# A change to a kernel

A Trainium2 kernel in raw Bass. Each change is traced through the code before it is run; then its result is given, and at the end why.

## The inputs

The reference program's inputs, by name, type and shape:

~~~text
x: float32 [12500, 64]
src: int32 [212500]
dst: int32 [212500]
edge_type_4: int32 [212500]
edge_weight: float32 [212500]
L0_gnn_W: float32 [4, 64, 64]
L0_gnn_b: float32 [4, 64]
L0_gnn_w_ih: float32 [192, 64]
L0_gnn_w_hh: float32 [192, 64]
L0_gnn_b_ih: float32 [192]
L0_gnn_b_hh: float32 [192]
L1_gnn_W1a: float32 [64, 128]
L1_gnn_b1a: float32 [128]
L1_gnn_W1b: float32 [128, 128]
L1_gnn_b1b: float32 [128]
L1_gnn_W2a: float32 [128, 128]
L1_gnn_b2a: float32 [128]
L1_gnn_W2b: float32 [128, 64]
L1_gnn_b2b: float32 [64]
L2_gnn_W: float32 [64, 64]
L2_gnn_b: float32 [64]
L2_gnn_gamma: float32 [64]
L2_gnn_beta: float32 [64]
L3_gnn_W_self: float32 [64, 64]
L3_gnn_b_self: float32 [64]
L3_gnn_W_neigh: float32 [64, 64]
L3_gnn_b_neigh: float32 [64]
~~~

## The kernel

This version passes the check below. Parts that the changes do not touch are left out, as marked.

~~~python
import concourse.bass as bass
from concourse import mybir
from contextlib import ExitStack
N = 12500
H = 64
E = 212500
K = 4
HID = 128
P = 128
NT = -(-N // P)
NP = NT * P
LAST = N - (NT - 1) * P
# ... lines 13 to 36 left out
G_TILES = 6
GROUPS = -(-NT // G_TILES)
SLOTS = 5
NS = 96
SB, NI = 4, 24
# ... lines 42 to 49 stand in the diff
IDX, DL, DK, LO, W0, W1, W2, PEN, CLS, DT = range(REC)
STILE, TYPE = IDX, DK
# ... lines 52 to 57 stand in the diff
CHUNK = NS // G_TILES
PAIRS = CHUNK // 2
EIGHT = 8
OCTS = CHUNK // EIGHT
AHEAD_G = 8
GSTEPS = GROUPS * G_TILES
ECOLS = 1664
EPAD = P * ECOLS
NCLS = K * NS
WPAIRS = NT // 2
FOLD = 24
P_GIN1, P_GIN2A, P_GIN2B, P_GCN, P_SAGE = 4, 5, 6, 7, 8
# ... lines 70 to 76 left out
def build(nc, x, src, dst, edge_type, edge_weight, g_W, g_b, g_w_ih, g_w_hh, g_b_ih, g_b_hh,
          W1a, b1a, W1b, b1b, W2a, b2a, W2b, b2b, gcn_W, gcn_b, gamma, beta,
          W_self, b_self, W_neigh, b_neigh, out):
    fp32, bf16, i32, i16 = mybir.dt.float32, mybir.dt.bfloat16, mybir.dt.int32, mybir.dt.int16
    fp8 = mybir.dt.float8e4
    ALU, ACT, AX = mybir.AluOpType, mybir.ActivationFunctionType, mybir.AxisListType
    ds = bass.ds
    table = [nc.dram_tensor(f"node_rows{p}", [NP, 3 * H], bf16) for p in range(NPASS)]
# ... lines 85 to 91 stand in the diff
    top = ExitStack()
    def sb(name, shape, dt):
        return top.enter_context(nc.sbuf_tensor(name, shape, dt))
    def sem(name):
        return top.enter_context(nc.semaphore(name))
    xs = sb("xs", [P, NT, H], fp32)
    hs = sb("hs", [P, NT, H], fp32)
    rows_now = sb("rows_now", [P, NT, 3 * H], bf16)
# ... lines 100 to 106 left out
        def take(self, n, dt):
            size = {bf16: 2, i16: 2, fp8: 1}.get(dt, 4)
            self.at = -(-self.at // 32) * 32
            a = self.at // size
            self.at += n * size
            assert self.at <= self.size, (self.at, self.size)
            return self.views[dt][:, a:a + n]
# ... lines 114 to 118 left out
        c.at = 2 * SB * RUN * n
# ... lines 120 to 131 left out
    c.at = max(c.at, joined_end)
# ... lines 133 to 135 left out
    loh_at = [c.take(LB * K * P, bf16) for _ in range(2)]
    ring = c.take(3 * LB * CW, bf16).rearrange("p (s f) -> p s f", f=CW)
# ... lines 138 to 144 stand in the diff
    c = Carver(hs_flat, 4 * NT * H)
    src_l, dst_l, type_l = [c.take(ECOLS, i32) for _ in range(3)]
# ... lines 147 to 156 left out
    QC = ECOLS // 4
    rec_stage = [c.take(QC * REC, fp32).rearrange("p (n f) -> p n f", f=REC) for _ in range(2)]
# ... lines 159 to 186 stand in the diff
    left_base = c.take(2, fp32)
    XC = 14
# ... lines 189 to 191 left out
    lane_hot = [prod[:, a * WC * P:(a + 1) * WC * P].rearrange("p (n c) -> p n c", c=P) for a in range(2)]
    prods = prod.rearrange("p (n c) -> p n c", c=NCLS)
    counts = sb("counts", [P, NT, K + 1], fp32)
# ... lines 195 to 197 left out
    tile_col = sb("tile_col", [P, 2], fp32)
# ... lines 199 to 207 left out
    eye_bf = sb("eye_bf", [P, P], bf16)
# ... lines 209 to 259 left out
    agg_sb = sb("agg_sb", [P, K * H], fp32)
    state = [sb(f"state{i}", [P, P], fp32) for i in range(2)]
    turned = sb("turned", [P, 3 * P], fp32)
    gate = sb("gate", [P, 2 * H], fp32)
    cand = sb("cand", [P, H], fp32)
    cand_t = sb("cand_t", [P, H], fp32)
    delta = sb("delta", [P, H], fp32)
# ... lines 267 to 272 stand in the diff
    stage = sb("stage", [P, 3, 2, 3 * H], bf16)
    out_rows = stage[:, :, 0, 0:2 * H].bitcast(fp32)
# ... lines 275 to 282 left out
    ps_agg = [top.enter_context(nc.psum_tensor(f"ps_agg{i}", [P, 1024], fp32)) for i in range(2)]
    ps_pair = [top.enter_context(nc.psum_tensor(f"ps_pair{i}", [P, 512], fp32)) for i in range(2)]
# ... lines 285 to 317 left out
    sums_picked = [sem(f"sums_picked{i}") for i in range(2)]
# ... lines 319 to 324 stand in the diff
    left_copied = sem("left_copied")
    recs_mended = sem("recs_mended")
# ... lines 327 to 344 left out
    pool_ran = sem("pool_ran")
    sp_ran = sem("sp_ran")
# ... lines 347 to 365 left out
    sum_taken = sem("sum_taken")
# ... lines 367 to 427 left out
    QTR = [slice(a * QC, (a + 1) * QC) for a in range(4)]
# ... lines 429 to 437 left out
    class At:
# ... lines 439 to 442 left out
        def d(self, more=0):
            return self.i * 6 + (self.jj + more)
        def tiles(self, more=0):
            return self.i * 6 + (self.base + more)
        def slot3(self, more=0):
            return (self.base + more) % 3
        def uses3(self, more=0):
            return self.i * 2 + (self.base + more) // 3
        def slot6(self, more=0):
            return (self.base + more) % 6
        def uses6(self, more=0):
            return self.i + (self.base + more) // 6
        def half(self, more=0):
            return (self.base + more) % 2
# ... lines 457 to 464 left out
        def three(self, more=0):
            return (self.base + more) % 3
        def backs(self, more=0):
            return self.i * 2 + (self.base + more) // 3 + 1
        def two(self, more=0):
# ... lines 470 to 475 left out
        def steps(self, more=0):
            return self.i * 6 + (self.n + more)
        def pairs(self, more=0):
# ... lines 479 to 483 left out
        def buf(self, more=0):
            return (self.n + more) % 3
        def uses(self, more=0):
# ... lines 487 to 491 left out
        def chunk(self, more=0):
            return (self.n + more) % G_TILES
        def group(self, more=0):
# ... lines 495 to 507 left out
    def next_chunk(at):
        ahead = at.jj + AHEAD_G - GSTEPS
# ... lines 510 to 542 left out
    def _(sp):
        def load_x():
            sp.dma_start(xs[:, 0:NT - 1, :], x[0:(NT - 1) * P, :].rearrange("(d p) f -> p d f", p=P)
                         ).then_inc(x_loaded, 16)
            sp.dma_start(xs[0:LAST, NT - 1, :], x[(NT - 1) * P:N, :]).then_inc(x_loaded, 16)
        sp.wait_ge(pads_set, 1)
        for t, to in ((dst, dst_l), (src, src_l), (edge_type, type_l), (edge_weight, w_l)):
# ... lines 550 to 566 left out
        sp.wait_ge(pads_stored, 16)
        sp.wait_ge(start_ready, 1)
# ... lines 569 to 575 stand in the diff
        def store_grid(q):
            sp.wait_ge(grid_copied, q * 2 + 2)
            sp.sem_inc(sp_ran, 1)
# ... lines 579 to 584 stand in the diff
        def load_back(q):
            sp.wait_ge(grid_stored, q * 16 + 16)
            sp.sem_inc(sp_ran, 1)
# ... lines 588 to 594 left out
        def store_hot(g):
            sp.wait_ge(src_hot_made, g + 1)
            sp.sem_inc(sp_ran, 1)
            sp.dma_start(src_onehots.ap()[ds(g * P, P), :], oh_all_words
                         ).then_inc(src_hot_stored, 16)
# ... lines 600 to 605 stand in the diff
            store_grid(q)
            if not (known and q == 0):
# ... lines 608 to 621 left out
        sp.wait_ge(lo_used, WPAIRS - 1)
# ... lines 623 to 626 left out
        sp.wait_ge(left_stored, 16 * WPAIRS)
# ... lines 628 to 630 left out
        sp.sem_inc(setup_done, 1)
# ... lines 632 to 635 left out
        def load_weights(at, more):
            n = (at.jj + more) % 3
            v = W0 - DL
            sp.dma_start(grec[n][0:ROWS], grid_vals.ap()[ds(at.d(more) * GM, GM), :]
# ... lines 640 to 645 stand in the diff
            j, g = (at.jj + more) % G_TILES, at.i + (at.jj + more) // G_TILES
            if j == 0:
                for b in range(2):
                    sp.wait_ge(raw_written[b], at.i * 48 + (51 * at.p + 3 * ((at.jj + more) // G_TILES) + 3) * 16)
                    sp.sem_inc(sp_ran, 1)
            if at.joined():
                if not (isinstance(at.i, int) and at.base + more < 3):
                    sp.wait_ge(rows_used, at.tiles(more - 2))
                    sp.sem_inc(sp_ran, 1)
# ... lines 655 to 662 left out
        def store_rows(at):
# ... lines 664 to 667 left out
            sp.sem_inc(sp_ran, 1)
# ... lines 669 to 704 left out
        def one_pass(p):
            sp.wait_ge(tile_summed, NT * p + CREDIT_T)
            if p == P_SAGE:
                sp.wait_ge(ch_lo, NCH)
                sp.dma_start(rows_of(p), rows_now[:, :, :]).then_inc(sage_written, 16)
# ... lines 710 to 730 left out
            long_loop(sp, p, 3, one_tile)
            store_rows(At(p, NT - 3))
            store_rows(At(p, NT - 2))
            if p < P_GCN:
                sp.wait_ge(tile_summed, NT * p + CREDIT_T + 6 * CHUNK)
                reload(p, 5)
            store_rows(At(p, NT - 1))
            if p < P_GCN:
                sp.wait_ge(tile_summed, NT * (p + 1) + CREDIT_T)
                reload(p, 6)
            for x3 in range(3):
                sp.wait_ge(stored[x3], stored_before(p + 1, x3))
        for x3 in range(3):
            sp.sem_inc(stored[x3], STORE_KEPT)
# ... lines 745 to 750 left out
    def _(pool):
# ... lines 752 to 765 left out
        g.memset(pad_recs[:, :, DT:DT + 1], float(NT + 1)).then_inc(pads_set, 1)
# ... lines 767 to 786 left out
        pool.sem_inc(pool_ran, 1)
        pool.wait_ge(dst_stored, 16)
        pool.sem_inc(pool_ran, 1)
# ... lines 790 to 795 stand in the diff
            pool.sem_inc(pool_ran, 1)
            pool.wait_ge(tile_summed, at.tiles(CREDIT_T - 2))
            pool.sem_inc(pool_ran, 1)
# ... lines 799 to 807 left out
        for p in range(NPASS):
            if p == P_SAGE:
                rest_of = squares.rearrange("p (d f) -> p d f", f=H)
                pool.wait_ge(bn_scale, 1)
                for a in range(NCH):
                    hc = hs[:, a * CH:(a + 1) * CH, :]
                    g.tensor_tensor(hc, hc, bn_gamma[:, :].rearrange("p (o f) -> p o f", o=1)
                                    .to_broadcast([P, CH, H]), ALU.mult).then_inc(ch_scaled, 1)
                for a in range(NCH + 1):
# ... lines 817 to 821 left out
                    if a >= 1:
                        pool.wait_ge(ch_mid, a)
                        at = slice((a - 1) * CH, a * CH)
                        g.tensor_tensor(rows_now[:, at, 2 * H:3 * H], rest_of[:, at, :], rows_now[:, at, H:2 * H],
                                        ALU.subtract).then_inc(ch_lo, 1)
# ... lines 827 to 835 left out
    def _(pe):
        mm, turn = nc.tensor.matmul, nc.tensor.transpose
# ... lines 838 to 865 left out
        mm(ps_pair[0][0:K, 0:3 * H], bias_k[:, :], ihT[:, :], start=True, stop=True).then_inc(products_made, 1)
# ... lines 867 to 869 left out
        def place_pair(q, first):
# ... lines 871 to 884 left out
            mm(ps_pair[0][:, P + 2:P + 6], ones_b[:, :], row_total, start=True, stop=True).then_inc(base_summed, 1)
# ... lines 886 to 888 left out
            for t in range(2):
                for n in range(WC):
                    last = mm(ps_agg[t][0:GM, 512:512 + NCLS], grid_now[:, t, n, :, :].rearrange("p v u -> p (v u)"),
# ... lines 892 to 902 stand in the diff
        with pe.Fori(1, WPAIRS) as q:
# ... lines 904 to 907 left out
        def general_sums(at):
            p, acc = at.p, ps_agg[at.half()]
# ... lines 910 to 918 left out
            with pe.If(0 < full):
                pe.wait_ge(pair_copied, (step_of(at) if has_step(at) else Step(GSTEPS * (p + 1))).pairs())
                pe.sem_inc(pe_ran, 1)
                with pe.Fori(0, tiles_in_group(at)) as j:
                    lo = pe.value_load(full_lo[0:1, ds(g * G_TILES + j, 1)], min_val=0, max_val=EBATCH)
                    hi = pe.value_load(full_hi[0:1, ds(g * G_TILES + j, 1)], min_val=0, max_val=EBATCH)
                    with pe.If(lo < hi):
                        clear(True)
                        with pe.Fori(lo, hi):
                            pe.reg_add(answers, answers, 1)
                            pe.wait_ge(general_dve, answers)
                            mm(ps_pair[1][:, 0:P], spread, eye_bf[:, :], start=True, stop=True).then_inc(general_pe, 1)
# ... lines 931 to 977 left out
        def grid(at, lo, hi):
            p, acc = at.p, ps_agg[at.half()]
            if lo == 0:
                pe.wait_ge(doh_made, at.tiles(1))
                if at.joined():
                    pe.wait_ge(parts_made, at.tiles(1))
# ... lines 984 to 1000 left out
        def left_over_batch(at, b):
            p, u, acc = at.p, at.slot3(), ps_agg[at.half()]
            if b == 0:
                pe.wait_ge(loh_made, at.tiles(1))
                pe.wait_ge(rows_gathered[u], at.uses3(3) * (16 * LB))
            end = b == LB - 1
            ohs = loh_at[at.half()]
            if p < P_SAGE:
                for k in range(K if p < P_GIN1 else 1):
                    hot = ohs[:, (b * K + k) * P:(b * K + k + 1) * P] if p < P_GIN1 else ohs[:, b * P:(b + 1) * P]
                    for x in range(3):
# ... lines 1012 to 1023 stand in the diff
                              ring[:, u * LB + b, 0:3 * H], start=False, stop=end and a == 2)
            if end:
                last.then_inc(tile_summed, 1)
        def turn_sums(at):
            p = at.p
            pe.wait_ge(sum_taken, at.tiles(1))
# ... lines 1030 to 1069 left out
        def second_product(at):
# ... lines 1071 to 1083 left out
            mm(ps_turn[:, 2 * P:2 * P + n], ones_f[0:1, :], bias, start=False, stop=True).then_inc(mlp_summed, 1)
        def one_tile(at):
            first = isinstance(at.i, int) and at.jj == 0
# ... lines 1087 to 1094 left out
            if at.p < P_SAGE:
# ... lines 1096 to 1102 left out
                left_over_batch(at, 0)
                left_over_batch(at, 1)
# ... lines 1105 to 1114 stand in the diff
            grid(at, 4, 8)
            if prev is not None:
# ... lines 1117 to 1126 left out
            left_over_batch(at, 1)
            sum_pair(6)
# ... lines 1129 to 1135 stand in the diff
                cols, part = CH * H, CH * H // 2
                for a in range(NCH):
# ... lines 1138 to 1158 left out
            end = At(p, NT - 1)
# ... lines 1160 to 1169 left out
    def _(act):
        a_ = nc.scalar.activation
        act.wait_ge(pads_set, 2)
        for to, frm in weight_pieces:
# ... lines 1174 to 1180 left out
        for n in range(NT // XC):
            at = slice(n * XC, (n + 1) * XC)
            a_(rows_now[:, at, 0:H], xs[:, at, :], ACT.Copy).then_inc(x_high, 1)
        def x_middle(n):
            at = slice(n * XC, (n + 1) * XC)
            act.wait_ge(x_rest, n + 1)
            a_(rows_now[:, at, H:2 * H], x_left[n % 2], ACT.Copy).then_inc(x_mid, 1)
        def copy_ranks(q):
            for t in range(2):
                act.wait_ge(rank_summed[t], q + 1)
                a_(before[t], ps_agg[t][:, 0:NCLS], ACT.Copy).then_inc(rank_copied[t], 1)
        def copy_slots(q, first):
            if not first:
                act.wait_ge(grid_stored, q * 16)
                act.sem_inc(act_ran, 1)
            for t in range(2):
                act.wait_ge(grid_placed[t], q + 1)
                a_(grid_out[0:GM, t, :], ps_agg[t][0:GM, 512:512 + NCLS], ACT.Copy).then_inc(grid_copied, 1)
            if not first:
                act.wait_ge(left_stored, q * 16)
# ... lines 1201 to 1207 stand in the diff
                x_middle(n)
            copy_ranks(u)
            copy_slots(u, u == 0)
        act.wait_ge(x_low, NT // XC)
        act.dma_start(rows_of(0), rows_now[:, :, :]).then_inc(first_stored, 16)
# ... lines 1213 to 1216 left out
        def copy_pair(s, m):
# ... lines 1218 to 1220 left out
            if s.joined():
                a_(raw_f[s.raw()][0:ROWS, 2 * m:2 * m + 2, :, :],
                   ps_oct[s.bank(m)][0:ROWS, :].rearrange("p (i b f) -> p i b f", i=2, b=SB),
                   ACT.Copy).then_inc(pair_copied, 1)
                return
            a_(raw[s.raw()][0:ROWS, m // 2, 2 * (m % 2):2 * (m % 2) + 2, 0:3 * H],
               ps_pair[m % 2][0:ROWS, 0:6 * H].rearrange("p (b f) -> p b f", b=2), ACT.Copy).then_inc(pair_copied, 1)
        def move_out(s):
            act.wait_ge(pair_copied, s.pairs(OCTS if s.joined() else PAIRS))
            act.sem_inc(act_ran, 1)
# ... lines 1231 to 1281 left out
        def high(at):
# ... lines 1283 to 1285 left out
            to, frm, _ = parts(at)
# ... lines 1287 to 1293 left out
        def middle(at):
# ... lines 1295 to 1297 left out
            to, _, frm = parts(at)
            act.wait_ge(rest_made, at.i * 6 + lo_before(p) + at.jj + 1)
            a_(to[:, :, H:2 * H], frm, ACT.Copy).then_inc(mid_made, 1)
        def one_tile(at):
            first = isinstance(at.i, int) and at.jj == 0
# ... lines 1303 to 1334 left out
        for p in range(NPASS):
# ... lines 1336 to 1369 left out
            end, normed = At(p, NT - 1), p in (3, P_GIN2B, P_SAGE)
# ... lines 1371 to 1387 left out
    def _(dve):
# ... lines 1389 to 1396 left out
        v.tensor_copy(dst_f, dst_l).then_inc(dst_made, 1)
# ... lines 1398 to 1400 left out
        def record_part(n):
            at, rec = QTR[n], rec_stage[n % 2]
            def word(f):
                return rec[:, :, f]
# ... lines 1405 to 1407 left out
            v.tensor_scalar(s_i, src_l[:, at], 7, None, ALU.arith_shift_right)
            v.tensor_scalar(lo_i, src_l[:, at], P - 1, None, ALU.bitwise_and)
# ... lines 1410 to 1415 stand in the diff
            v.tensor_scalar(word(DL), dl_i, 1.0, None, ALU.add)
            v.tensor_scalar(word(LO), lo_i, 1.0, None, ALU.add)
# ... lines 1418 to 1426 stand in the diff
            v.tensor_copy(w_bf[1], w_rest)
            v.tensor_tensor(pos_b, pos_a, type_l[:, at], ALU.add)
            dve.drain()
            v.tensor_copy(word(W1), w_bf[1])
# ... lines 1431 to 1436 stand in the diff
            cols = to[:, :].rearrange("j (p a) -> j a p", a=ECOLS // P)
# ... lines 1438 to 1442 left out
        v.tensor_scalar(key_f, key_f, float(KEY0), None, ALU.subtract).then_inc(key_made, 1)
# ... lines 1444 to 1447 left out
        v.tensor_copy(row_i[0:NT + 1, :], ps_pair[1][0:NT + 1, 0:1]).then_inc(row_index, 1)
# ... lines 1449 to 1457 left out
        v.scalar_tensor_tensor(out=start_f[0:NT + 1, :], in0=row_f[0:NT + 1, :], scalar=float(ECOLS),
                               in1=start_f[0:NT + 1, :], op0=ALU.mult, op1=ALU.add).then_inc(start_made, 1)
        record_part(3)
        dve.wait_ge(start_turned, 1)
        v.tensor_copy(start_i[:, :], ps_pair[1][0:1, P:P + NT + 1]).then_inc(start_ready, 1)
# ... lines 1463 to 1480 left out
        def x_rest_of(n):
# ... lines 1482 to 1484 left out
            v.tensor_tensor(x_left[n % 2], xs[:, at, :], rows_now[:, at, 0:H], ALU.subtract).then_inc(x_rest, 1)
        def x_low_of(n):
            at = slice(n * XC, (n + 1) * XC)
            dve.wait_ge(x_mid, n + 1)
            v.tensor_tensor(rows_now[:, at, 2 * H:3 * H], x_left[n % 2], rows_now[:, at, H:2 * H], ALU.subtract
                            ).then_inc(x_low, 1)
# ... lines 1491 to 1501 stand in the diff
            dve.drain()
# ... lines 1503 to 1508 left out
            def rank_in_lower(t):
                dve.wait_ge(rank_copied[t], q + 1)
                v.tensor_tensor(prods, hot[t], before[t].rearrange("p (o c) -> p o c", o=1)
                                .to_broadcast([P, WC, NCLS]), ALU.mult).then_inc(sums_picked[t], 1)
            for t in range(2):
                if not first:
                    dve.wait_ge(grid_placed[t], q)
                    dve.sem_inc(dve_ran, 1)
                one_hots(hot[t], NCLS, key_i, t).then_inc(hot_made[t], 1)
            if not first:
                mend_left(q - 1)
                for t in range(2):
                    dve.wait_ge(left_placed[t], q)
                dve.sem_inc(dve_ran, 1)
# ... lines 1523 to 1533 left out
            for t in range(2):
                dve.wait_ge(rank_folded[t], q + 1)
                v.tensor_reduce(out=rank[:, t, :], in_=(ps_turn, ps_gate)[t][:, 0:WC * FOLD]
                                .rearrange("p (n c) -> p n c", c=FOLD), axis=AX.X, op=ALU.add)
# ... lines 1538 to 1545 stand in the diff
            for t in range(2):
                v.tensor_tensor_scan(out=left_sum[:, t, :], data0=ones_f[:, 0:WC], data1=left[:, t, :], initial=0.0,
                                     op0=ALU.mult, op1=ALU.add)
            dve.drain()
            v.tensor_copy(row_total[:, 0:2], left_sum[:, :, WC - 1])
# ... lines 1551 to 1568 stand in the diff
            v.tensor_copy(left_base, ps_pair[0][:, P:P + 2])
            v.tensor_scalar(over_col[:, :], ps_pair[0][:, P + 2:P + 4], float(LEFT), None, ALU.is_gt)
            v.tensor_scalar(wide_col[:, :], ps_pair[0][:, P + 4:P + 6], float(WIN), None, ALU.is_ge)
# ... lines 1572 to 1578 stand in the diff
            v.tensor_scalar(batch_i, spare_i, 7, None, ALU.arith_shift_right)
# ... lines 1580 to 1586 stand in the diff
            at_place(batch)
# ... lines 1588 to 1597 stand in the diff
            dve.drain()
        def mend_left(q):
# ... lines 1600 to 1612 stand in the diff
                dve.wait_ge(src_hot_stored, waits)
            dve.sem_inc(dve_ran, 1)
# ... lines 1615 to 1672 left out
        def tile(t, at):
            return t[:, ds(at.d(), 1), :].rearrange("p o f -> p (o f)")
# ... lines 1675 to 1678 left out
        def twice(columns, rows, n):
            return columns.rearrange("p (g o) -> p g o", o=1).to_broadcast([rows, n, 2])
        def halves(hots, n):
            return hots.rearrange("p (g h o) -> p g h o", g=n, o=2)
        def make_grid(at, more):
# ... lines 1684 to 1687 left out
            if at.p == P_SAGE:
                n, ws = (at.jj + more) % 3, edge_ws[at.half(more)][0:ROWS]
# ... lines 1690 to 1697 left out
        def make_left(at, more):
            rec, ws, hots = lrec[at.slot6(more)], left_ws[at.half(more)], loh_at[at.half(more)]
            dve.wait_ge(lrec_landed[at.slot6(more)], at.uses6(more + 6) * 16)
            if at.p < P_GIN1:
                for b in range(LB):
                    last = v.tensor_scalar(hots[:, b * K * P:(b + 1) * K * P], iota512[:, :],
                                           rec[:, b, 2:3], None, ALU.is_equal)
                last.then_inc(loh_made, 1)
# ... lines 1706 to 1712 stand in the diff
            last = v.tensor_tensor(to[plain], numbers(P, LB), spread(ws[:, 3, :], P, LB), ALU.is_equal)
# ... lines 1714 to 1726 left out
                            ).then_inc(parts_made, 1)
        def take_state(at):
# ... lines 1729 to 1745 stand in the diff
                    v.tensor_tensor(agg_sb[:, :], agg_sb[:, :], more[:, 0:K * H], ALU.add)
                    if p == 0:
                        n = tile(counts, at)[:, 1:K + 1]
                        v.tensor_tensor(n, n, more[:, K * H:EXTRA], ALU.add)
                    dve.drain()
                last = v.tensor_copy(state[at.half()][:, H:H + K + 1], tile(counts, at))
# ... lines 1752 to 1761 stand in the diff
                if p == P_SAGE:
                    dve.drain()
                    last = v.tensor_scalar(to, to, inv_n[:, ds(at.d(), 1)], None, ALU.mult)
            last.then_inc(sum_taken, 1)
# ... lines 1766 to 1770 left out
        def normalize(at):
# ... lines 1772 to 1786 left out
            if p == P_GIN2B:
                v.tensor_scalar(row[:, 0:H], to, rsqrt_n[:, ds(at.d(), 1)], None, ALU.mult).then_inc(row_made, 1)
# ... lines 1789 to 1846 left out
        def general_sums(at):
            p, acc = at.p, ps_agg[at.half()]
            g = at.i + at.jj // G_TILES
            lo_hot, spread, msg, hots = general_views(at)
            typed = acc[:, :].rearrange("p (k w) -> p k w", k=K)
# ... lines 1852 to 1855 left out
            with dve.Fori(0, tiles_in_group(at)) as j:
# ... lines 1857 to 1859 left out
                with dve.If(lo < hi):
# ... lines 1861 to 1917 left out
                    if p < P_GIN1:
                        last = v.tensor_reduce(out=extra[:, ds(j, 1), 0:K * H].rearrange("p o (k f) -> p (o k) f", k=K),
                                               in_=typed[:, :, 0:3 * H].rearrange("p k (a f) -> p k f a", a=3),
                                               axis=AX.X, op=ALU.add)
# ... lines 1922 to 1924 left out
                    else:
                        last = v.tensor_reduce(out=extra[:, ds(j, 1), 0:H].rearrange("p o f -> p (o f)"),
                                               in_=acc[:, 0:3 * H].rearrange("p (a f) -> p f a", a=3),
                                               axis=AX.X, op=ALU.add)
# ... lines 1929 to 1931 left out
        def one_tile(at, careful=False):
# ... lines 1933 to 1964 left out
        def bn_and_norm():
# ... lines 1966 to 1981 left out
            v.tensor_reduce(out=var_all[:, :], in_=ps_gate[:, 0:CH * H // 2].rearrange("p (n f) -> p f n", f=H),
                            axis=AX.X, op=ALU.add).then_inc(bn_var_copied, 1)
# ... lines 1984 to 2014 left out
        for p in range(NPASS):
# ... lines 2016 to 2044 left out
            older, end = At(p, NT - 2), At(p, NT - 1)
# ... lines 2046 to 2072 left out
~~~

## The check

Each version is built for the chip and then run in the instruction-level simulator with its race detector on. The run must end, and the outputs must be finite and agree with the reference within bounds. A version can fail by a data race, a semaphore race, a deadlock, NaN or inf, wrong values, a read of memory that it has not written, or a refusal by the build. The simulator fills memory that was never written with NaN and refuses most reads of bytes that still belong to an earlier tile.

## Change 1, to the kernel above

~~~diff
--- before.py
+++ after.py
@@ -42,8 +42,9 @@
 ROWS = SLOTS * NI
 GB = K * SB
 TILE_SLOTS = ROWS * GB
-LB = 5
+LB = 4
 LEFT = LB * P
+RECS = LB + 1
 WC = 18
 WIN = WC * P
 REC = 10
@@ -52,6 +53,7 @@
 GV = W2 - DL + 1
 GM = GV * SLOTS
 LV = W2 + 1
+OWN_W, OWN_N = K, LV
 CW = 3 * H + 2
 RUN = SB * CW
 RUN_F = SB * H
@@ -85,7 +87,7 @@
     edge_recs = nc.dram_tensor("edge_recs", [EPAD + WIN, REC], fp32)
     dst_rows = nc.dram_tensor("dst_rows", [P, ECOLS], fp32)
     grid_vals = nc.dram_tensor("grid_vals", [NT * GM, NCLS], bf16)
-    left_recs = nc.dram_tensor("left_recs", [NT * P, LB * 8], fp32)
+    left_recs = nc.dram_tensor("left_recs", [NT * P, RECS * 8], fp32)
     src_onehots = nc.dram_tensor("src_onehots", [GROUPS * P, NS * P // 2], bf16)
     bounce = nc.dram_tensor("bounce", [GROUPS * ROWS, NI * RUN], bf16)
     bounce_f = nc.dram_tensor("bounce_f", [GROUPS * ROWS, NI * RUN_F], fp32)
@@ -138,7 +140,7 @@
     grec = [c.take(3 * GB, bf16).rearrange("p (a g) -> p a g", a=3) for _ in range(3)]
     edge_ws = [c.take(6 * GB, bf16).rearrange("p (a g) -> p a g", a=3) for _ in range(2)]
     left_ws = [c.take(8 * LB, bf16).rearrange("p (a g) -> p a g", a=4) for _ in range(2)]
-    lrec = [c.take(LB * 8, fp32).rearrange("p (g f) -> p g f", f=8) for _ in range(6)]
+    lrec = [c.take(RECS * 8, fp32).rearrange("p (g f) -> p g f", f=8) for _ in range(6)]
     squares = work[:, 0:NT * H]
     c = Carver(hs_flat, 4 * NT * H)
     doh_three = [c.take(3 * GB * P, bf16) for _ in range(2)]
@@ -159,28 +161,31 @@
     c = Carver(rows_flat.bitcast(fp32), 6 * NT * H)
     pad_recs = c.take(WC * REC, fp32).rearrange("p (n f) -> p n f", f=REC)
     s_i, lo_i, dt_i, dl_i, sb_i = [c.take(QC, i32) for _ in range(5)]
-    below96, cls_f, pos_a, pos_b, w_rest = [c.take(QC, fp32) for _ in range(5)]
+    below96, cls_f, pos_a, pos_b, w_rest, own_f, own_at, other = [c.take(QC, fp32) for _ in range(8)]
     w_bf = [c.take(QC, bf16) for _ in range(2)]
     c = Carver(work[:, :], WORK)
     lo_two = c.take(2 * TILE_SLOTS, bf16)
     oh_all = c.take(NS * P, fp8).rearrange("p (s q) -> p s q", q=P)
     oh_all_words = oh_all.rearrange("p s q -> p (s q)").bitcast(bf16)
     dst_two = c.take(2 * GB, bf16).rearrange("p (t n) -> p t n", t=2)
-    win = [[c.take(WC * REC, fp32).rearrange("p (n f) -> p n f", f=REC) for _ in range(2)] for _ in range(2)]
+    win = [c.take(2 * WC * REC, fp32).rearrange("p (t n f) -> p t n f", t=2, f=REC) for _ in range(2)]
     hot_b = c.take(WC * NCLS, bf16)
     before = c.take(NCLS, bf16), c.take(NCLS, bf16)
     prod = c.take(WC * NCLS, bf16)
     key_i, lane_i = [c.take(4 * WC, i16).rearrange("p (t n o) -> p t n o", t=2, o=2) for _ in range(2)]
     same = c.take(2 * WC * WC, bf16).rearrange("p (t n m) -> p t n m", t=2, m=WC)
     earlier = c.take(WC * WC, bf16).rearrange("p (o n m) -> p o n m", o=1, m=WC)
-    here, key, rank, ahead, left, left_sum, spare_pos, batch = [
-        c.take(2 * WC, fp32).rearrange("p (t n) -> p t n", t=2) for _ in range(8)]
+    here, key, rank, ahead, left, left_sum, spare_pos, batch, own, placed, own_here = [
+        c.take(2 * WC, fp32).rearrange("p (t n) -> p t n", t=2) for _ in range(11)]
+    own_type = c.take(2 * WC * K, fp32).rearrange("p (t n k) -> p t n k", t=2, k=K)
+    own_two = c.take(4, fp32).rearrange("p (t k) -> p t k", t=2)
+    own_one = [c.take(2, fp32) for _ in range(2)]
     spare_i, batch_i = [c.take(2 * WC, i32).rearrange("p (t n) -> p t n", t=2) for _ in range(2)]
     places = c.take(2 * WC * SLOTS, fp32).rearrange("p (t n u) -> p t n u", t=2, u=SLOTS)
     grid_now = c.take(2 * WC * GM, bf16).rearrange("p (t n v u) -> p t n v u", t=2, n=WC, u=SLOTS)
-    left_now = c.take(2 * WC * LB * LV, bf16).rearrange("p (t n b v) -> p t n b v", t=2, n=WC, b=LB)
+    left_now = c.take(2 * WC * RECS * LV, bf16).rearrange("p (t n b v) -> p t n b v", t=2, n=WC, b=RECS)
     grid_out = c.take(2 * NCLS, bf16).rearrange("p (t c) -> p t c", t=2)
-    left_out = c.take(2 * LB * 8, fp32).rearrange("p (t b f) -> p t b f", t=2, b=LB)
+    left_out = c.take(2 * RECS * 8, fp32).rearrange("p (t b f) -> p t b f", t=2, b=RECS)
     room_all = c.take(NT, fp32)
     row_total = c.take(4, bf16)
     span_f = c.take(NT, fp32)[0:1, :]
@@ -267,6 +272,7 @@
     hidT = sb("hidT", [P, P], fp32)
     row = sb("row", [P, HID], fp32)
     y = sb("y", [P, H], fp32)
+    own_x = [delta, cand]
     o = sb("o", [P, H], fp32)
     mlp = sb("mlp", [P, H], fp32)
     left_over = sb("left_over", [P, HID], fp32)
@@ -319,6 +325,9 @@
     rank_folded = [sem(f"rank_folded{i}") for i in range(2)]
     grid_made = sem("grid_made")
     left_made = sem("left_made")
+    own_known = sem("own_known")
+    own_made = sem("own_made")
+    own_mended = sem("own_mended")
     grid_placed = [sem(f"grid_placed{i}") for i in range(2)]
     left_placed = [sem(f"left_placed{i}") for i in range(2)]
     grid_copied = sem("grid_copied")
@@ -569,7 +578,7 @@
         def load_windows(q, par):
             for t in range(2):
                 at = sp.value_load(start_i[0:1, ds(q * 2 + t, 1)], min_val=0, max_val=E)
-                sp.dma_start(win[par][t], edge_recs.ap()[ds(at, WIN), :].rearrange("(p n) f -> p n f", n=WC)
+                sp.dma_start(win[par][:, t, :, :], edge_recs.ap()[ds(at, WIN), :].rearrange("(p n) f -> p n f", n=WC)
                              ).then_inc(win_loaded[par], 16)
         def two_tiles(q):
             return grid_vals.ap()[ds(q * (2 * GM), 2 * GM), :]
@@ -579,6 +588,8 @@
             sp.dma_start(two_tiles(q).rearrange("(t r) c -> r t c", t=2), grid_out[0:GM]).then_inc(grid_stored, 16)
         def store_left(q):
             sp.wait_ge(recs_mended, q + 1)
+            sp.sem_inc(sp_ran, 1)
+            sp.wait_ge(own_mended, q + 1)
             sp.sem_inc(sp_ran, 1)
             sp.dma_start(left_recs.ap()[ds(q * (2 * P), 2 * P), :].rearrange("(t p) n -> p t n", t=2),
                          left_out.rearrange("p t b f -> p t (b f)")).then_inc(left_stored, 16)
@@ -600,6 +611,8 @@
         def windows(i, u, known):
             q = i * 6 + u
             sp.wait_ge(left_made, q + 1)
+            sp.sem_inc(sp_ran, 1)
+            sp.wait_ge(own_made, q + 1)
             sp.sem_inc(sp_ran, 1)
             if not (known and q + 2 >= WPAIRS):
                 load_windows(q + 2, u % 2)
@@ -640,6 +653,9 @@
                          .rearrange("(v u) c -> v (u c)", u=SLOTS)[v:v + 3, :]
                          .rearrange("v (p n) -> p v n", n=GB)).then_inc(grec_landed[n], 16)
         def load_recs(at, more):
+            if not (isinstance(at.i, int) and at.base + more < 6):
+                sp.wait_ge(sum_taken, at.tiles(more - 5))
+                sp.sem_inc(sp_ran, 1)
             sp.dma_start(lrec[at.slot6(more)].rearrange("p n f -> p (n f)"), left_recs.ap()[ds(at.d(more) * P, P), :]
                          ).then_inc(lrec_landed[at.slot6(more)], 16)
         def load_msgs(at, more):
@@ -790,6 +806,43 @@
         pool.indirect_dma_start(out=open_rows[0:NT + 1, :], out_offset=None, in_=dst_rows.ap(),
                                 in_offset=bass.IndirectOffsetOnAxis(ap=row_i[0:NT + 1, 0:1], axis=0)
                                 ).then_inc(open_row_in, 16)
+        def own_fields(q, par):
+            two, to = win[par], left_now[:, :, :, LB, :]
+            pool.wait_ge(own_known, q + 1)
+            pool.sem_inc(pool_ran, 1)
+            g.tensor_scalar(own_here, own, 0.0, None, ALU.is_lt)
+            for k in range(K):
+                g.tensor_scalar(own_type[:, :, :, k], two[:, :, :, TYPE], float(k), None, ALU.is_equal)
+            pool.drain()
+            flags = own_here.rearrange("p t (n o) -> p t n o", o=1)
+            g.tensor_tensor(to[:, :, :, 0:K], own_type, flags.to_broadcast([P, 2, WC, K]), ALU.mult)
+            g.tensor_tensor(to[:, :, :, K:LV], two[:, :, :, W0:W2 + 1], flags.to_broadcast([P, 2, WC, LV - K]), ALU.mult
+                            ).then_inc(own_made, 1)
+        def own_sums(q):
+            to = left_out[:, :, LB, :]
+            pool.wait_ge(left_copied, q * 2 + 2)
+            pool.sem_inc(pool_ran, 1)
+            g.tensor_tensor(to[:, :, 0:LV], to[:, :, 0:LV],
+                            room_all[:, ds(q * 2, 2)].rearrange("p (t o) -> p t o", o=1).to_broadcast([P, 2, LV]), ALU.mult)
+            pool.drain()
+            g.tensor_tensor(own_two, to[:, :, 0:2], to[:, :, 2:4], ALU.add)
+            g.tensor_tensor(own_one[0], to[:, :, K], to[:, :, K + 1], ALU.add)
+            pool.drain()
+            g.tensor_tensor(own_one[1], own_two[:, :, 0], own_two[:, :, 1], ALU.add)
+            g.tensor_tensor(to[:, :, OWN_W], own_one[0], to[:, :, K + 2], ALU.add)
+            pool.drain()
+            g.tensor_scalar(to[:, :, OWN_N], own_one[1], 1.0, None, ALU.add).then_inc(own_mended, 1)
+        def own_pair(q, par):
+            for t in range(2):
+                pool.wait_ge(left_placed[t], q)
+            pool.sem_inc(pool_ran, 1)
+            own_fields(q, par)
+            own_sums(q - 1)
+        own_fields(0, 0)
+        with pool.Fori(0, (WPAIRS - 1) // 2) as h:
+            for par in range(2):
+                own_pair(h * 2 + (par + 1), (par + 1) % 2)
+        own_sums(WPAIRS - 1)
         pool.wait_ge(setup_done, 1)
         def one_tile(at):
             pool.wait_ge(lrec_landed[at.slot6()], at.uses6(6) * 16)
@@ -892,11 +945,12 @@
                               hot[t][:, n, :], start=n == 0, stop=n == WC - 1)
                 last.then_inc(grid_placed[t], 1)
             pe.wait_ge(left_made, q + 1)
+            pe.wait_ge(own_made, q + 1)
             if not first:
                 pe.wait_ge(left_copied, q * 2)
             for t in range(2):
                 for n in range(WC):
-                    last = mm(ps_pair[t][:, 0:LB * LV], lane_hot[t][:, n, :],
+                    last = mm(ps_pair[t][:, 0:RECS * LV], lane_hot[t][:, n, :],
                               left_now[:, t, n, :, :].rearrange("p b v -> p (b v)"), start=n == 0, stop=n == WC - 1)
                 last.then_inc(left_placed[t], 1)
         place_pair(0, True)
@@ -1012,12 +1066,7 @@
                         n = H + (1 if p == 0 and x == 2 else 0)
                         last = mm(acc[:, k * TYPE_W:k * TYPE_W + n], hot,
                                   ring[:, u * LB + b, x * H:x * H + n], start=False,
-                                  stop=end and p < P_GIN1 and k == K - 1 and x == 2)
-                if end and p >= P_GIN1:
-                    for x in range(3):
-                        last = mm(acc[:, 0:H], eye_bf[:, :],
-                                  rows_now[:, ds(at.d(), 1), x * H:(x + 1) * H].rearrange("p o f -> p (o f)"),
-                                  start=False, stop=x == 2)
+                                  stop=end and k == (K if p < P_GIN1 else 1) - 1 and x == 2)
             else:
                 for a in range(3):
                     last = mm(acc[:, 0:3 * H], ohs[:, (a * LB + b) * P:(a * LB + b + 1) * P],
@@ -1105,10 +1154,9 @@
                 if prev is not None and at.p != P_GCN:
                     second_product(prev)
                 left_over_batch(at, 2)
-                left_over_batch(at, 3)
                 if prev is not None and at.p == P_GCN:
                     second_product(prev)
-                left_over_batch(at, 4)
+                left_over_batch(at, 3)
                 return
             grid(at, 0, 4)
             sum_pair(1)
@@ -1129,7 +1177,6 @@
             left_over_batch(at, 2)
             sum_pair(7)
             left_over_batch(at, 3)
-            left_over_batch(at, 4)
         pe.sem_inc(tile_summed, CREDIT_T)
         for p in range(NPASS):
             if p == P_SAGE:
@@ -1201,7 +1248,7 @@
                 act.sem_inc(act_ran, 1)
             for t in range(2):
                 act.wait_ge(left_placed[t], q + 1)
-                a_(left_out[:, t, :, 0:LV], ps_pair[t][:, 0:LB * LV].rearrange("p (b v) -> p b v", b=LB), ACT.Copy
+                a_(left_out[:, t, :, 0:LV], ps_pair[t][:, 0:RECS * LV].rearrange("p (b v) -> p b v", b=RECS), ACT.Copy
                    ).then_inc(left_copied, 1)
         for u in range(6):
             for n in range(2 * u, min(2 * u + 2, NT // XC)):
@@ -1410,6 +1457,7 @@
             v.tensor_scalar(dt_i, dst_l[:, at], 7, None, ALU.arith_shift_right)
             v.tensor_scalar(dl_i, dst_l[:, at], P - 1, None, ALU.bitwise_and)
             v.tensor_copy(w_bf[0], w_l[:, at])
+            v.tensor_tensor(own_f, src_l[:, at], dst_l[:, at], ALU.is_equal)
             dve.drain()
             v.tensor_scalar(word(STILE), s_i, float(NT), None, ALU.subtract)
             v.tensor_copy(word(TYPE), type_l[:, at])
@@ -1418,9 +1466,12 @@
             v.tensor_copy(word(W0), w_bf[0])
             v.tensor_scalar(sb_i, s_i, SB - 1, None, ALU.bitwise_and)
             v.tensor_scalar(below96, s_i, float(NS), None, ALU.is_lt)
-            v.tensor_scalar(word(PEN), s_i, float(NS), 1000.0, ALU.is_ge, ALU.mult)
+            v.scalar_tensor_tensor(out=own_at, in0=dl_i, scalar=float(LEFT), in1=own_f, op0=ALU.add, op1=ALU.mult)
+            v.tensor_scalar(other, own_f, -1000.0, 1000.0, ALU.mult, ALU.add)
             v.tensor_copy(word(DT), dt_i)
             dve.drain()
+            v.scalar_tensor_tensor(out=other, in0=s_i, scalar=float(NS), in1=other, op0=ALU.is_ge, op1=ALU.mult)
+            v.scalar_tensor_tensor(out=below96, in0=own_f, scalar=0.0, in1=below96, op0=ALU.is_equal, op1=ALU.mult)
             v.tensor_tensor(w_rest, w_l[:, at], word(W0), ALU.subtract)
             v.scalar_tensor_tensor(out=pos_a, in0=sb_i, scalar=-0.75, in1=s_i, op0=ALU.mult, op1=ALU.add)
             dve.drain()
@@ -1431,6 +1482,7 @@
             v.tensor_scalar(cls_f, pos_b, float(SB), 1.0, ALU.mult, ALU.add)
             dve.drain()
             v.tensor_tensor(word(CLS), cls_f, below96, ALU.mult)
+            v.tensor_tensor(word(PEN), other, own_at, ALU.subtract)
             v.tensor_tensor(word(W2), w_rest, word(W1), ALU.subtract).then_inc(recs_made, 1)
         def keep_edges(n, to):
             dve.wait_ge(edges_turned, n + 1)
@@ -1491,11 +1543,14 @@
         def rank_pair(q, uses, par, first, spare_work):
             two = win[par]
             dve.wait_ge(win_loaded[par], uses * 32)
-            for t in range(2):
-                v.tensor_scalar(here[:, t, :], two[t][:, :, DT], tile_col[:, t:t + 1], None, ALU.is_equal)
-            dve.drain()
-            for t in range(2):
-                v.tensor_tensor(key[:, t, :], two[t][:, :, CLS], here[:, t, :], ALU.mult)
+            v.tensor_tensor(here, two[:, :, :, DT],
+                            tile_col[:, :].rearrange("p (t o) -> p t o", o=1).to_broadcast([P, 2, WC]), ALU.is_equal)
+            dve.drain()
+            v.tensor_tensor(key, two[:, :, :, CLS], here, ALU.mult)
+            if not first:
+                dve.wait_ge(own_made, q)
+            v.scalar_tensor_tensor(out=own, in0=two[:, :, :, PEN], scalar=0.0, in1=here, op0=ALU.min, op1=ALU.mult
+                                   ).then_inc(own_known, 1)
             dve.drain()
             v.tensor_copy(key_i.rearrange("p t n o -> p (t n) o"),
                           key.rearrange("p t (n o) -> p (t n) o", o=1).to_broadcast([P, 2 * WC, 2]))
@@ -1538,8 +1593,7 @@
             dve.drain()
             v.tensor_tensor(rank, rank, ahead, ALU.add)
             dve.drain()
-            for t in range(2):
-                v.tensor_tensor(key[:, t, :], rank[:, t, :], two[t][:, :, PEN], ALU.add)
+            v.tensor_tensor(key, rank, two[:, :, :, PEN], ALU.add)
             dve.drain()
             v.scalar_tensor_tensor(out=left, in0=key, scalar=float(SLOTS), in1=here, op0=ALU.is_ge, op1=ALU.mult)
             dve.drain()
@@ -1551,18 +1605,20 @@
             v.tensor_reduce(out=wide_col[:, :], in_=here, axis=AX.X, op=ALU.add)
             dve.drain()
             v.tensor_copy(row_total[:, 2:4], wide_col[:, :]).then_inc(totals_made, 1)
-            v.tensor_tensor(spare_pos, left_sum, left, ALU.subtract)
+            v.scalar_tensor_tensor(out=spare_pos, in0=left_sum, scalar=-1.0, in1=left, op0=ALU.add, op1=ALU.mult)
+            v.scalar_tensor_tensor(out=placed, in0=own, scalar=0.0, in1=left, op0=ALU.is_lt, op1=ALU.add)
             def at_place(numbers):
                 v.tensor_tensor(places, numbers.rearrange("p t (n o) -> p t n o", o=1).to_broadcast([P, 2, WC, SLOTS]),
                                 place_row[:, :].rearrange("p (a b u) -> p a b u", a=1, b=1)
                                 .to_broadcast([P, 2, WC, SLOTS]), ALU.is_equal)
             at_place(rank)
             dve.drain()
+            v.tensor_tensor(spare_pos, spare_pos, own, ALU.subtract)
             for t in range(2):
                 last = v.tensor_tensor(grid_now[:, t, :, :, :],
                                        places[:, t, :, :].rearrange("p n (o u) -> p n o u", o=1)
                                        .to_broadcast([P, WC, GV, SLOTS]),
-                                       two[t][:, :, DL:W2 + 1].rearrange("p n (v o) -> p n v o", o=1)
+                                       two[:, t, :, DL:W2 + 1].rearrange("p n (v o) -> p n v o", o=1)
                                        .to_broadcast([P, WC, GV, SLOTS]), ALU.mult)
             last.then_inc(grid_made, 1)
             dve.wait_ge(base_summed, q + 1)
@@ -1572,7 +1628,8 @@
             dve.drain()
             v.tensor_tensor(over_col[:, :], over_col[:, :], wide_col[:, :], ALU.max)
             for t in range(2):
-                v.tensor_scalar(spare_i[:, t, :], spare_pos[:, t, :], left_base[:, t:t + 1], None, ALU.add)
+                v.scalar_tensor_tensor(out=spare_i[:, t, :], in0=left[:, t, :], scalar=left_base[:, t:t + 1],
+                                       in1=spare_pos[:, t, :], op0=ALU.mult, op1=ALU.add)
             dve.drain()
             v.tensor_copy(full_row[:, ds(q * 2, 2)], over_col[0:1, :])
             v.tensor_scalar(room_all[:, ds(q * 2, 2)], over_col[:, :], -1.0, 1.0, ALU.mult, ALU.add)
@@ -1580,7 +1637,7 @@
             v.tensor_scalar(spare_i, spare_i, P - 1, None, ALU.bitwise_and)
             dve.drain()
             v.tensor_copy(batch, batch_i)
-            v.scalar_tensor_tensor(out=spare_pos, in0=spare_i, scalar=1.0, in1=left, op0=ALU.add, op1=ALU.mult)
+            v.scalar_tensor_tensor(out=spare_pos, in0=spare_i, scalar=1.0, in1=placed, op0=ALU.add, op1=ALU.mult)
             dve.drain()
             v.tensor_copy(lane_i.rearrange("p t n o -> p (t n) o"),
                           spare_pos.rearrange("p t (n o) -> p (t n) o", o=1).to_broadcast([P, 2 * WC, 2]))
@@ -1588,10 +1645,10 @@
             dve.drain()
             for t in range(2):
                 one_hots(lane_hot[t], P, lane_i, t)
-                last = v.tensor_tensor(left_now[:, t, :, :, :],
-                                       places[:, t, :, :].rearrange("p n (b o) -> p n b o", o=1)
+                last = v.tensor_tensor(left_now[:, t, :, 0:LB, :],
+                                       places[:, t, :, 0:LB].rearrange("p n (b o) -> p n b o", o=1)
                                        .to_broadcast([P, WC, LB, LV]),
-                                       two[t][:, :, 0:LV].rearrange("p n (o v) -> p n o v", o=1)
+                                       two[:, t, :, 0:LV].rearrange("p n (o v) -> p n o v", o=1)
                                        .to_broadcast([P, WC, LB, LV]), ALU.mult)
             last.then_inc(left_made, 1)
             v.tensor_scalar(tile_col[:, :], tile_col[:, :], 2.0, None, ALU.add)
@@ -1600,13 +1657,14 @@
             dve.wait_ge(left_copied, q * 2 + 2)
             dve.sem_inc(dve_ran, 1)
             for t in range(2):
-                v.tensor_scalar(left_out[:, t, :, DL:TYPE + 1], left_out[:, t, :, DL:TYPE + 1],
+                v.tensor_scalar(left_out[:, t, 0:LB, DL:TYPE + 1], left_out[:, t, 0:LB, DL:TYPE + 1],
                                 room_all[:, ds(q * 2 + t, 1)], None, ALU.mult)
-            v.scalar_tensor_tensor(out=left_out[:, :, :, IDX].bitcast(i32), in0=left_out[:, :, :, LO], scalar=float(NT),
-                                   in1=left_out[:, :, :, STILE], op0=ALU.mult, op1=ALU.add)
-            dve.drain()
-            v.scalar_tensor_tensor(out=left_out[:, :, :, DK], in0=left_out[:, :, :, TYPE], scalar=float(P),
-                                   in1=left_out[:, :, :, DL], op0=ALU.mult, op1=ALU.add).then_inc(recs_mended, 1)
+            out = left_out[:, :, 0:LB, :]
+            v.scalar_tensor_tensor(out=out[:, :, :, IDX].bitcast(i32), in0=out[:, :, :, LO], scalar=float(NT),
+                                   in1=out[:, :, :, STILE], op0=ALU.mult, op1=ALU.add)
+            dve.drain()
+            v.scalar_tensor_tensor(out=out[:, :, :, DK], in0=out[:, :, :, TYPE], scalar=float(P),
+                                   in1=out[:, :, :, DL], op0=ALU.mult, op1=ALU.add).then_inc(recs_mended, 1)
         def src_hot(q, j, waits):
             dve.wait_ge(lo_back, q * 32 + 32)
             if waits is not None:
@@ -1706,7 +1764,7 @@
                 return
             weights = range(3) if at.p == P_SAGE else ()
             for a, f in [(3, DL)] + [(a, W0 + a) for a in weights]:
-                v.tensor_copy(ws[:, a, :].rearrange("p (g o) -> p g o", o=2), twice(rec[:, :, f], P, LB))
+                v.tensor_copy(ws[:, a, :].rearrange("p (g o) -> p g o", o=2), twice(rec[:, 0:LB, f], P, LB))
             dve.drain()
             plain = 3 if at.p == P_SAGE else 0
             to = [halves(hots[:, a * LB * P:(a + 1) * LB * P], LB) for a in range(4)]
@@ -1729,17 +1787,27 @@
             if at.p < P_GIN1:
                 v.tensor_reduce(out=state[at.half()][:, 0:H],
                                 in_=tile(rows_now, at).rearrange("p (a f) -> p f a", a=3), axis=AX.X, op=ALU.add)
-            elif at.p in (P_GIN2B, P_SAGE):
+            elif at.p < P_SAGE:
+                v.tensor_reduce(out=own_x[at.half()][:, :],
+                                in_=tile(rows_now, at).rearrange("p (a f) -> p f a", a=3), axis=AX.X, op=ALU.add)
+            if at.p in (P_GIN2B, P_SAGE):
                 v.tensor_copy(state[at.half()][:, 0:H], tile(hs if at.p == P_GIN2B else xs, at))
         def take_sums(at, careful=False):
             p, acc = at.p, ps_agg[at.half()]
             more = extra[:, at.place(), :]
+            own_rec = lrec[at.slot6()][:, LB, :]
             dve.wait_ge(tile_summed, at.tiles(CREDIT_T + 1))
             if p < P_GIN1:
                 typed = acc[:, 0:K * TYPE_W].rearrange("p (k w) -> p k w", k=K)
+                to = agg_sb[:, :].rearrange("p (k f) -> p k f", k=K)
                 if p == 0:
-                    v.tensor_copy(counts[:, ds(at.d(), 1), 1:K + 1].rearrange("p o k -> p (o k)"), typed[:, :, H])
-                v.tensor_copy(agg_sb[:, :].rearrange("p (k f) -> p k f", k=K), typed[:, :, 0:H])
+                    v.tensor_tensor(counts[:, ds(at.d(), 1), 1:K + 1].rearrange("p o k -> p (o k)"), typed[:, :, H],
+                                    own_rec[:, 0:K], ALU.add)
+                v.tensor_tensor(to, own_rec[:, 0:K].rearrange("p (k o) -> p k o", o=1).to_broadcast([P, K, H]),
+                                state[at.half()][:, 0:H].rearrange("p (o f) -> p o f", o=1).to_broadcast([P, K, H]),
+                                ALU.mult)
+                dve.drain()
+                v.tensor_tensor(to, to, typed[:, :, 0:H], ALU.add)
                 if p == 0 or careful:
                     dve.drain()
                 if careful:
@@ -1752,10 +1820,15 @@
             else:
                 to = tile(hs, at) if p == P_GIN2A else agg_sb[:, 0:H]
                 if p == P_SAGE:
-                    last = v.tensor_reduce(out=to, in_=acc[:, 0:3 * H].rearrange("p (a f) -> p f a", a=3), axis=AX.X,
-                                           op=ALU.add)
+                    v.tensor_reduce(out=to, in_=acc[:, 0:3 * H].rearrange("p (a f) -> p f a", a=3), axis=AX.X,
+                                    op=ALU.add)
+                    dve.drain()
+                    v.scalar_tensor_tensor(out=to, in0=tile(xs, at), scalar=own_rec[:, OWN_W:OWN_W + 1], in1=to,
+                                           op0=ALU.mult, op1=ALU.add)
                 else:
-                    last = v.tensor_copy(to, acc[:, 0:H])
+                    dve.drain()
+                    last = v.scalar_tensor_tensor(out=to, in0=own_x[at.half()][:, :], scalar=own_rec[:, OWN_N:OWN_N + 1],
+                                                  in1=acc[:, 0:H], op0=ALU.mult, op1=ALU.add)
                 if careful:
                     dve.drain()
                     last = v.tensor_tensor(to, to, more[:, 0:H], ALU.add)
~~~

### Trace

1. The hunks in the diff's order.
   - Constants: LB 5 to 4, LEFT 640 to 512, RECS = 5, OWN_W = 4, OWN_N = 7.
   - `left_recs` and `lrec` keep five records per row.
   - Setup carves: three more QC columns, `win` merged over t, and new `own`, `placed`, `own_here`, `own_type`, `own_two`, `own_one`.
   - `own_x = [delta, cand]`, and semaphores `own_known`, `own_made`, `own_mended`.
   - SP: new waits in `store_left`, `windows` and `load_recs`.
   - Pool: `own_fields`, `own_sums`, and a loop over pairs.
   - PE: waits `own_made`, uses RECS columns, drops the identity matmul and batch 4.
   - ACT: copies RECS records.
   - DVE: new `record_part`, `rank_pair`, `mend_left`, `make_left`, `take_state`, `take_sums`.

2. Shapes. With IDX..W2 = 0..6, LV = 7. RECS*LV = 35 fp32 columns in `ps_pair[t]`, the same 35 as before, far below one 512-column bank. OWN_N = 7 is the eighth word of each record and lies inside `f=8`. `own_sums` writes it, so no reader of OWN_N meets an unwritten word.

3. Space. The `rows_flat` carve holds 6*98*64 = 37632 bytes. A QC column is 416*4 = 1664 bytes. Thirteen of them are 21632, `pad_recs` is 720 and `w_bf` is 1664, so about 24 KB. In WORK the setup grows by roughly 1.2 KB, while `loh_at` and `ring` shrink. WORK itself is not printed, so that total cannot be formed.

4. Record encoding. For a self edge `own_f` = 1, so `own_at` = dl+512 and `other` = -1000+1000 = 0. PEN = -(dl+512) and CLS = 0. For any other edge `own_at` = 0, and PEN is 1000 or 0 as before. Is each value drained before use? `own_f` is drained before `own_at` and `other`; those are drained before the in-place forms; three more drains precede the write of `word(PEN)`. Closed.

5. Placement. `own` = min(PEN,0)*here = -(dl+512). `key` is rank plus PEN, far below SLOTS, so `left` = 0. `spare_pos` = (left_sum-1)*left - own gives dl+512; its subtraction stands after a drain. `>> 7` gives batch 4 and `& 127` gives lane dl. `placed` is 1, so lane dl+1 goes to `lane_i`. DVE fills batches 0:LB from `places[..., 0:LB]`, which is zero for batch 4. Pool fills slice LB from the flag. A left-over beyond 512 can also reach batch 4, but its own flag is 0, and `over_col` sets `room_all` to 0. The encoding is consistent.

6. Sums. PE adds the flagged types and weights per node lane. `own_sums` multiplies by room, then forms OWN_N = sum of four counts + 1. OWN_W = three weight pieces, written after the drain that follows the read of column K. The +1 replaces the removed identity matmul, and stays when the room is 0. Values agree for GIN and GCN; SAGE adds OWN_W times `xs`.

7. Pool handshake, pair 0: `own_fields(0,0)` waits `own_known` >= 1, which DVE raises after `win_loaded`. PE waits `own_made` >= 1 before reading slice LB. Pair 1: Pool waits `left_placed` >= 1, so PE has finished with slice LB. It then makes the fields and runs `own_sums(0)` after `left_copied` >= 2. DVE waits `own_made` >= q before rewriting `own`. Last: WPAIRS = 49, h runs 24 times, pairs 1 to 48, then `own_sums(48)`. Could this cycle? `own_made` for q needs only pair q-1 placed and `own_sums(q-2)`. Neither needs pair q, so no cycle appears.

8. Do reused windows race? `windows` waits both `left_made` and `own_made` at q+1 before loading q+2 into the same `win`. `room_all` for pair q is written before drains and `left_made`, which reaches Pool through PE and ACT. DVE mends records 0:LB while Pool mends record LB, disjoint bytes. SP stores after both `recs_mended` and `own_mended`. Clean.

9. Pool reads across its own instructions. The Trainium skill's GPSIMD engine page warns that consecutive Pool instructions are no barrier between cores when one reads partitions another core wrote. Here every operand keeps its partition, and `pool.drain()` stands between producer and consumer in both helpers.

10. `lrec` lifetime. A load of tile d+more reuses the slot of tile d+more-6; the new wait asks `sum_taken` >= tiles(more-5), exactly that tile plus one. `sum_taken` is raised by the last instruction of `take_sums`, after the reads of `own_rec`. `make_left` on the same queue waited `lrec_landed` for the slot. The call sites of `load_recs` are not printed, so the position of its wait in SP order is open.

11. PE removal. `stop` moves to x == 2 of batch 3, and `tile_summed` still rides on that last matmul. The `rows_now` read moves to DVE in `take_state`, which the GRU passes already did through the same view. The later row writers of that tile follow DVE products of the tile such as `row_made`. `own_x` borrows `delta` and `cand`; their other uses lie in omitted lines, and by their names they belong to the GRU passes.

12. Same-engine reads. The Trainium skill's VectorE page states that the pipeline flush does not make a read after a write safe. In the later passes `take_sums` has `dve.drain()` before reading `own_x`. For p < P_GIN1 it reads `state[...][:, 0:H]`, written by `take_state`, after only `dve.wait_ge(tile_summed, ...)`. Is there a drain between them? None is printed in either function. `one_tile`, which places the calls, is omitted, and the GRU work with its drains may stand between. The question stays open; if the calls adjoin, this is a data race. The following `dve.drain()` does cover `to` before its in-place add. In SAGE the reduce is drained before its reuse.

13. Weighing: the printed handshakes, encodings and lifetimes all close. The riskiest new access is the GRU read of `state` in `take_sums`, which no printed line closes. The riskiest closed one is Pool's write of slice LB, closed by `left_placed[t]` >= q and `own_made` >= q+1. No printed line proves a fault, so a pass is the likelier forecast, with a data race on `state` next.

Verdict before the run: it passes the check (chance of passing: 60 in 100).

### Result

The version failed with a data race.

~~~text
RaceCondition: Single-core race (core 0)
WRITE(rows_now) without proper synchronization with prior op READ(rows_now) which is DVE instruction #12418, but this WRITE is only synchronized with DVE instructions through #12417. The current op is SDMA packets on HWDGE queue of SP (qSPDynamicHW) engines 0,1,2,3,4,5,6,7,8,9,10,11,12,13,14,15 (#2758 on engine 0).
Prior Instruction I-220599 : DVE TensorReduce out=[dt.float32@cand_set:[[64, 128], [1, 64]]] in=[dt.bfloat16@rows_now_set+18624:[[18816, 128], [1, 64], [64, 3]]] op=AluOpType.add axis=AxisListType.X 
Current Instruction I-9903 :  SP DMACopy wait:S[stored2]>=3088 out=[dt.bfloat16@rows_now_set+18432:[[18816, 128], [1, 384]]] in=[dt.bfloat16@node_rows6_set+18432:[[18816, 128], [1, 384]]] queue=qSPDynamicHW mode=Copy oob_is_err=True cce_op=AluOpType.bypass single_packet=False ant_dge_precooked=True  update:S[rows_loaded6]+=16
~~~

## Trying a fix

SP's reload writes `rows_now` columns 18432 to 18815, which are tiles 96 and 97, from `node_rows6`, while DVE #12418 reads tile 97 (97*192 = 18624) into `cand`, that is `own_x[1]`. SP is ordered only through DVE #12417. `table[6]` feeds pass 6, so this is `reload(5, 6)`, gated by `tile_summed`. That count covered the dropped identity matmuls on PE; it does not cover the `tensor_reduce` that the change put into `take_state`. Step 11's appeal to row products fails here: pass 5 leaves its sums in `hs`, and likely stores no rows. The repair has to supply an order after DVE's read: `sum_taken`, raised later on the same queue. `reload(p, 5)` has the same printed gate for tile 95, so it gets the same wait.

~~~diff
--- before.py
+++ after.py
@@ -750,8 +750,10 @@
             if p < P_GCN:
                 sp.wait_ge(tile_summed, NT * p + CREDIT_T + 6 * CHUNK)
+                sp.wait_ge(sum_taken, NT * p + 6 * CHUNK)
                 reload(p, 5)
             store_rows(At(p, NT - 1))
             if p < P_GCN:
                 sp.wait_ge(tile_summed, NT * (p + 1) + CREDIT_T)
+                sp.wait_ge(sum_taken, NT * (p + 1))
                 reload(p, 6)
             for x3 in range(3):
~~~

`sum_taken` rises once a tile without a credit, as `turn_sums` and `load_recs` count it, so 96 and 98 tiles of the pass are the right totals. `take_state` must precede the `take_sums` that raises it. A deadlock would need DVE to await these reloads before finishing the same pass, which is unlikely. Earlier chunks reload in omitted lines and raised no message. The main risk is a hidden fault in passes 6 to 8, which the run may not have finished. Chance of passing: 77 in 100.

The patched version passed the check.

The pass bears out the cause: with SP also waiting on `sum_taken`, the reported pair is ordered and no later fault shows. The patch cures the fault in the simulator; the patched version was not run on a chip. Its wait before `reload(p, 5)` was not tested alone, so its need is unproven. In the patched version neither of the two reloads can overlap `take_sums` of the tiles it awaits. That earlier chunks reload in omitted lines was a guess. The body of `reload` and the order of calls in `one_tile` are left out too: that the write is `reload(5, 6)` is read from the table, the columns and `rows_loaded6` in the message, and that pass 5 stores no rows is inferred.

## Why change 1 failed

A wait protects a buffer's reader only if the counted increment follows that reader. Before the change, three matmuls on PE read the tile's `rows_now` in passes 4 to 7, and the third was the `last` that raised `tile_summed`, so the reload's wait included the read. On DVE a printed increment that can stand for it is `sum_taken`, which `take_sums` raises on or after the instruction that uses `own_x`.

A chip is exposed too (not run): the Trainium skill's architecture page says engines synchronise only through semaphores. A late reduce would add wrong own rows.

The trace in hindsight. Step 11 went wrong. It saw the read move from PE to DVE, then closed with "The later row writers of that tile follow DVE products of the tile such as `row_made`." The printed `row_made` increment stands under `if p == P_GIN2B`, and the writer in the message is an SP reload.

The printed pair `sp.wait_ge(tile_summed, NT * (p + 1) + CREDIT_T)` and `reload(p, 6)`, beside `last.then_inc(tile_summed, 1)` on PE, showed that the wait no longer counted the reader. The line `to = tile(hs, at) if p == P_GIN2A` showed that stored rows were no sure substitute. Step 11 also leaned on the GRU passes making the same read, without asking what orders their reload. Step 13 repeated the error: "the printed handshakes, encodings and lifetimes all close" was false for `rows_now`, and it named the read of `state` as the riskiest access instead.

Step 7 said that `own_made` for pair q "needs only pair q-1 placed and `own_sums(q-2)`"; `own_fields` also waits for `own_known` at q+1. DVE raises that after `win_loaded` and `own_made` >= q, so the omission makes no cycle.

Step 12's suspicion about `state` is not the reported pair. The patched version adds no drain for `p < P_GIN1` and passed the check; that settles nothing about a chip.

To carry over. When a change moves a buffer's read to another engine, find every later writer of those bytes, DMA reloads included, and check that it is ordered after the new reader, by its own wait, through other waits or by an explicit drain, and not only after the old one.
